# A change to a kernel

A Trainium2 kernel in raw Bass. Each change is traced through the code before it is run; then its result is given, and at the end why.

## The inputs

From the reference program:

~~~python
kernel_name = 'mk_gps_d1_gnn_r8_b8ba03'
~~~

The reference program's inputs, by name, type and shape:

~~~text
x: float32 [6250, 256]
src: int32 [206250]
dst: int32 [206250]
L0_gnn_W: float32 [2, 4, 512, 256]
L0_gnn_envW: float32 [2, 256, 4]
L0_gnn_envb: float32 [2, 4]
L0_mix_w_qkv: float32 [1536, 256]
L0_mix_w_out: float32 [256, 512]
L0_mix_b_out: float32 [256]
L0_ffn_attention_mask: float32 [8, 1, 1, 512]
L0_ffn_wr: float32 [256, 1]
L0_ffn_br: float32 [1]
L0_ffn_w1: float32 [256, 1024]
L0_ffn_b1: float32 [1024]
L0_ffn_w2: float32 [1024, 256]
L0_ffn_b2: float32 [256]
~~~

## The kernel

This version passes the check below. Parts that the changes do not touch are left out, as marked.

~~~python
import concourse.bass as bass
from concourse import mybir
from contextlib import ExitStack
import numpy as np
P = 128
N = 6250
D = 256
E = 206250
TG = 7
NT = TG * TG
NP = NT * P
GR = TG * P
HR = GR // 2
EXPERTS = 4
H = 1024
KV = 1024
HEAD = 64
EPS = 1e-5
F = 2048
BITS, ROW_BITS = 18, 11
EP = 125
EC = E // EP
CB = 13
NODE = (1 << CB) - 1
KEY_BASE = 0x40000000
KEY_PAD = 0x44000000
SPARE = 7168
A_ROWS = SPARE + (1 << (BITS - CB))
TURN = F // P
TURNS = E // F
LAST = -(-(E - TURNS * F) // P)
TOPK = N // 2 - 1
CH = 5
CHUNKS = CH * CH
SLOTS = CHUNKS * P
LIST_SPARE = 4096
FH = CH * P // 2
def before(j, ring):
    if j >= ring:
        return j - ring + 1
    return max(i for i in range(TG) if i % ring == j % ring) - TG + 1
def ge(eng, sem, value, nop=False):
    if not (isinstance(value, int) and value <= 0):
        eng.wait_ge(sem, value)
        if nop and not isinstance(value, int):
            eng.nop(nofuse=True)
def build(nc, x, src, dst, gw, envw, envb, wkv, wq, wo, bo, wr, br, w1, b1, w2, b2, out):
    f32, i32, f16 = mybir.dt.float32, mybir.dt.int32, mybir.dt.float16
    ALU = mybir.AluOpType
    ACT = mybir.ActivationFunctionType
    AX = mybir.AxisListType.X
    ctx = ExitStack()
    with ctx:
        def sb(name, shape, dt):
            return ctx.enter_context(nc.sbuf_tensor(name, shape, dt))
        def sem(name):
            return ctx.enter_context(nc.semaphore(name))
        def sems(name, n):
            return [sem(f"{name}{i}") for i in range(n)]
        def dram(name, shape, dt):
            return nc.dram_tensor(name, shape, dt).ap()
        class Carver:
            def __init__(self, base):
                self.base, self.at = base, 0
            def __call__(self, n, dt=f32):
                a = self.base[:, self.at:self.at + n]
                self.at += n
                assert self.at <= self.base.shape[1]
                return a if dt == f32 else a.bitcast(dt)
        ZW = NT * D
# ... lines 71 to 86 left out
        ones_f = sb("ones_f", [P, P], f32)
        tri = sb("tri", [P, P], f32)
# ... lines 89 to 100 left out
        wcol = sb("wcol", [P, NT], f32)
        bound = sb("bound", [P, 2 * TG], i32)
        ps = ctx.enter_context(nc.psum_tensor("ps", [P, 8, 512], f32))
# ... lines 104 to 134 left out
        xn2 = c(TG * D).rearrange("p (j d) -> p j d", j=TG)
        base = c(TG * D).rearrange("p (j d) -> p j d", j=TG)
        wr_sb, junk = c(D), c(D)
        br_sb = c(1)
# ... lines 139 to 144 left out
        xg = c(CH * D).rearrange("p (j d) -> p j d", j=CH)
        bg = c(CH * D).rearrange("p (j d) -> p j d", j=CH)
        yo = c(CH * D).rearrange("p (j d) -> p j d", j=CH)
        yt = c(2 * D).rearrange("p (j d) -> p j d", j=2)
        fj, fw = c(D), c(CH)
        u_t, cand, t1, take = c(1, i32), c(1, i32), c(1, i32), c(1, i32)
        hits, part = c(NT), c(1)
        gt, eq, cum, tot, scan, sel = c(NT), c(NT), c(NT), c(NT), c(NT), c(NT)
        ntot = c(1)
        nid, slot_i, skip_i = c(NT, i32), c(NT, i32), c(NT, i32)
        pad_ids = c(SLOTS - TOPK, i32)
        idx = c(CHUNKS, i32)
        cur_g, cur_s = c(CH, i32), c(CH, i32)
        A = dram("A", [A_ROWS << CB, 1], f16)
        A_tiles = A[0:NP << CB, :].rearrange("(ct p r) o -> p ct (r o)", p=P, r=NODE + 1)
        zero_rows = zs1[:].rearrange("p t s d -> p (t s d)")[:, 0:NP]
# ... lines 161 to 163 left out
        invd = dram("invd", [1, NP], f32)
        xn2d = dram("xn2d", [NP + P, D], f32)
        d_last, d_carry = dram("d_last", [P, 1], f32), dram("d_carry", [P, 1], f32)
        chosen = dram("chosen", [LIST_SPARE + NP, 1], i32)
        def rows(t):
            return t.rearrange("(n p) d -> p n d", p=P)
        consts = sem("consts")
# ... lines 171 to 174 left out
        zero_made, a_zeroed = sem("zero_made"), sem("a_zeroed")
# ... lines 176 to 189 left out
        w_done, acc_init, acc_done = sem("w_done"), sem("acc_init"), sem("acc_done")
        zn_ready, hi2_done, lo2_done, zn_st = sem("zn_ready"), sem("hi2_done"), sem("lo2_done"), sems("zn_st", 4)
        inv_st, inv_ld, xp_ld = sem("inv_st"), sem("inv_ld"), sems("xp_ld", TG)
        x1_done, var2_ready, std2_ready, end_ready = sem("x1_done"), sem("var2_ready"), sem("std2_ready"), sem("end_ready")
        end_st = sems("end_st", TG)
        wcol_ready, wcol_cut, cand_ready, counted, cnt_read = sem("wcol_ready"), sem("wcol_cut"), sem("cand_ready"), sem("counted"), sem("cnt_read")
        slots_ready, list_st, list_in, pads_st = sem("slots_ready"), sem("list_st"), sem("list_in"), sem("pads_st")
        idx_cp = sem("idx_cp")
        g_in, f_t, f_tc, h_done, h_act, y_done, y_read, yo_ready, y_st = (
            sems("g_in", CH), sem("f_t"), sem("f_tc"), sem("h_done"), sem("h_act"), sem("y_done"), sem("y_read"), sem("yo_ready"), sems("y_st", CH))
        fw_ready = sem("fw_ready")
        NSTEP = [0]
        T_ORDER = [(4, 5), (6,), (0, 1), (2, 3)]
        TB = len(T_ORDER)
        def bank(b, n=1):
            return ps[:, b:b + n, :].rearrange("p b c -> p (b c)")
        ps_sort = bank(0, 4)
# ... lines 207 to 215 left out
        def groups(eng, body, last_apart=False):
            body(0)
            with eng.Fori(1, TG - 1 if last_apart else TG) as g:
                body(g)
            if last_apart:
                body(TG - 1)
        @block.sync
        def _(sp):
# ... lines 224 to 244 left out
            def loads(g):
                for j in range(TG):
                    ge(sp, xn_done, g * TG - TG + j + 1, nop=True)
                    sp.dma_start(x_in[:, j, :], rows(x)[:, g * TG + j, :]).then_inc(x_ld[j], 16)
            def stores(g):
                for j in range(TG):
                    ge(sp, xn_done, g * TG + j + 1, nop=True)
                    sp.dma_start(rows(zd[0])[:, g * TG + j, :], xn[:, j, :]).then_inc(xn_st[j], 16)
                    ge(sp, xT_copied, g * TG + j + 1, nop=True)
                    sp.dma_start(xTd[:, g * TG + j, :], xnT[:, j, :]).then_inc(xT_st[j], 16)
# ... lines 255 to 264 left out
            def mix_loads(g):
                for j in range(TG):
                    ge(sp, xp_ready, g * TG - TG + j + 1, nop=True)
                    if isinstance(g, int) and g == 0:
                        sp.wait_ge(kv_done, NT)
                    sp.dma_start(x_in[:, j, :], rows(x)[:, g * TG + j, :]).then_inc(x_ld[j], 16)
                    sp.dma_start(xnT[:, j, :], xTd[:, g * TG + j, :]).then_inc(x_ld[j], 16)
            def mix_stores(g):
                for j in range(TG):
                    ge(sp, xp_ready, g * TG + j + 1, nop=True)
                    sp.dma_start(rows(xpd)[:, g * TG + j, :], xn[:, j, :]).then_inc(xp_st[j], 16)
# ... lines 276 to 294 left out
                def ends(g):
                    for j in range(TG):
                        ge(sp, end_ready, g * TG + j + 1, nop=True)
                        sp.dma_start(rows(xn2d[0:NP, :])[:, g * TG + j, :], xn2[:, j, :]).then_inc(end_st[j], 16)
                        sp.dma_start(rows(out[0:NP, :])[:, g * TG + j, :], base[:, j, :]).then_inc(end_st[j], 16)
                def z_loads(g, js):
                    for j in js:
                        ge(sp, acc_init, NT * l + g * TG - TG + j + 1, nop=True)
                        sp.dma_start(z_in[:, j, :], rows(zd[l])[:, g * TG + j, :]).then_inc(z_ld[j], 16)
# ... lines 304 to 335 left out
            sp.wait_ge(a_used, 4 * TG * TG)
            sp.wait_ge(w_done, 2 * NT)
            sp.dma_start(w2_sb, w2).then_inc(ffn_in, 16)
            sp.dma_start(b1_sb, b1).then_inc(ffn_in, 16)
            sp.dma_start(b2_sb, b2).then_inc(ffn_in, 16)
            sp.wait_ge(slots_ready, 2)
            sp.dma_start(chosen[TOPK:SLOTS, :].rearrange("s o -> o s"), pad_ids[0:1, :]).then_inc(pads_st, 16)
            sp.dma_start(xn2d[NP:NP + P, :], xn2[:, 0, :]).then_inc(pads_st, 16)
            sp.dma_start(out[NP:NP + P, :], xn2[:, 0, :]).then_inc(pads_st, 16)
            sp.wait_ge(pads_st, 48)
            sp.wait_ge(list_st, 16 * NT)
            sp.dma_start(idx, chosen[0:SLOTS, :].rearrange("(p c) o -> p (c o)", p=P)).then_inc(list_in, 16)
        @block.gpsimd
        def _(pool):
            nc.gpsimd.memset(ones_f[:], 1.0).then_inc(order_in, 1)
            pool.wait_ge(order_in, 1)
            nc.gpsimd.affine_select(out=ident[:], in_=ones_f[:], compare_op=ALU.is_equal, fill=0.0, base=0,
                                    pattern=[[-1, P]], channel_multiplier=1).then_inc(consts, 1)
            nc.gpsimd.iota(qid, pattern=[[0, 1]], base=0, channel_multiplier=1).then_inc(consts, 1)
            nc.gpsimd.iota(pos, pattern=[[1, F]], base=0, channel_multiplier=F,
                           allow_small_or_imprecise_dtypes=True).then_inc(consts, 1)
            nc.gpsimd.iota(same, pattern=[[1, F]], base=0, channel_multiplier=F).then_inc(consts, 1)
            nc.gpsimd.affine_select(out=tri[:], in_=ones_f[:], compare_op=ALU.is_ge, fill=0.0, base=0,
                                    pattern=[[1, P]], channel_multiplier=-1).then_inc(consts, 1)
            pool.wait_ge(a_zeroed, 16 * NT)
            pool.wait_ge(lists_ready, 2)
            by_turn = addr[:].rearrange("p (m q) -> p q m", q=P)
            by_turn_cnt = cnt16[:].rearrange("p (m q) -> p q m", q=P)
            cp = [0]
            def turn(i, s, n=TURN, sem_=None, q=None):
                q = 2 * i + s if q is None else q
                nc.gpsimd.tensor_copy(cur_addr[:, s, 0:n], by_turn[:, q, 0:n]).then_inc(idx_cp, 1)
                nc.gpsimd.tensor_copy(cur_cnt[:, s, 0:n], by_turn_cnt[:, q, 0:n]).then_inc(idx_cp, 1)
                ge(pool, idx_cp, 2 * q + 2, nop=True)
                for m in range(n):
                    nc.gpsimd.indirect_dma_start(A, bass.IndirectOffsetOnAxis(ap=cur_addr[:, s, m:m + 1], axis=0),
                                                 cur_cnt[:, s, m:m + 1], None).then_inc(scat[s] if sem_ is None else sem_, 16)
            def pair(i):
                for s in (0, 1):
                    if not (isinstance(i, int) and i == 0):
                        ge(pool, scat[s], 16 * TURN * i, nop=True)
                        pool.sem_inc(landed, 1)
                    turn(i, s)
            pair(0)
            with pool.Fori(1, TURNS // 2) as i:
                pair(i)
            pool.wait_ge(scat[0], 16 * TURN * (TURNS // 2))
            pool.sem_inc(landed, 1)
            turn(0, 0, LAST, scat[2], TURNS)
            pool.wait_ge(scat[1], 16 * TURN * (TURNS // 2))
            pool.sem_inc(landed, 1)
            pool.wait_ge(scat[2], 16 * LAST)
            pool.sem_inc(landed, 1)
            pool.wait_ge(wcol_ready, 1)
            nc.gpsimd.affine_select(out=wcol[:, NT - 1:NT], in_=wcol[:, NT - 1:NT], compare_op=ALU.is_ge,
                                    fill=-3.0e38, base=N - 1 - (NT - 1) * P, pattern=[[0, 1]],
                                    channel_multiplier=-1).then_inc(wcol_cut, 1)
            nc.gpsimd.iota(nid, pattern=[[P, NT]], base=0, channel_multiplier=1).then_inc(wcol_cut, 1)
            nc.gpsimd.iota(skip_i, pattern=[[P, NT]], base=LIST_SPARE, channel_multiplier=1).then_inc(wcol_cut, 1)
            nc.gpsimd.iota(pad_ids, pattern=[[1, SLOTS - TOPK]], base=NP, channel_multiplier=0).then_inc(wcol_cut, 1)
            pool.wait_ge(slots_ready, 1)
            for t in range(NT):
                nc.gpsimd.indirect_dma_start(chosen, bass.IndirectOffsetOnAxis(ap=slot_i[:, t:t + 1], axis=0),
                                             nid[:, t:t + 1], None).then_inc(list_st, 16)
            pool.wait_ge(list_in, 16)
            for j in range(TG):
                pool.wait_ge(end_st[j], 32 * TG)
            CP0 = 2 * TURNS + 2
            def gathers(g):
                ge(pool, h_done, 16 * g, nop=True)
                ge(pool, yo_ready, CH * g, nop=True)
                nc.gpsimd.tensor_copy(cur_g, idx[:, bass.ds(g * CH, CH)]).then_inc(idx_cp, 1)
                ge(pool, idx_cp, CP0 + 2 * g + 1, nop=True)
                for j in range(CH):
                    nc.gpsimd.indirect_dma_start(xg[:, j, :], None, xn2d,
                                                 bass.IndirectOffsetOnAxis(ap=cur_g[:, j:j + 1], axis=0)).then_inc(g_in[j], 16)
                    nc.gpsimd.indirect_dma_start(bg[:, j, :], None, out,
                                                 bass.IndirectOffsetOnAxis(ap=cur_g[:, j:j + 1], axis=0)).then_inc(g_in[j], 16)
            def scatters(g):
                if not (isinstance(g, int) and g == 0):
                    for j in range(CH):
                        ge(pool, y_st[j], 16 * g, nop=True)
                nc.gpsimd.tensor_copy(cur_s, idx[:, bass.ds(g * CH, CH)]).then_inc(idx_cp, 1)
                ge(pool, idx_cp, CP0 + 2 * g + 2, nop=True)
                for j in range(CH):
                    ge(pool, yo_ready, CH * g + j + 1, nop=True)
                    nc.gpsimd.indirect_dma_start(out, bass.IndirectOffsetOnAxis(ap=cur_s[:, j:j + 1], axis=0),
                                                 yo[:, j, :], None).then_inc(y_st[j], 16)
            gathers(0)
            scatters(0)
            with pool.Fori(1, CH) as g:
                gathers(g)
                scatters(g)
            for j in range(CH):
                pool.wait_ge(y_st[j], 16 * CH)
        @block.scalar
        def _(act):
            act.wait_ge(zero_made, 1)
            with act.Fori(0, NT) as t:
                act.dma_start(A_tiles[:, t, 0:NP], zero_rows).then_inc(a_zeroed, 16)
            a = sum(range(1, ROW_BITS + 1)) % 2
            c = 0
            for k in range(ROW_BITS + 1, BITS + 1):
                for stages in (k - ROW_BITS, ROW_BITS):
                    c += 1
                    act.wait_ge(tposed, 2 * c - 1)
                    nc.scalar.copy(keys[1 - a][:, 0:F // 2], ps_sort[:, 0:F // 2]).then_inc(half_copied, 1)
                    a = (a + 1 + stages) % 2
            act.wait_ge(a_zeroed, 16 * NT)
            def deviations(g):
                act.wait_ge(var_ready, g + 1)
                nc.scalar.activation(std[:], mv[:, :, 1], ACT.Sqrt, bias=eps[:]).then_inc(std_ready, 1)
            def first(g, more=True):
                for s in range(TG + 2):
                    if s == 5 and more:
# ... lines 451 to 483 left out
            for l in range(2):
                def layer(g):
                    G = g + TG * l
# ... lines 487 to 517 left out
                        act.wait_ge(var2_ready, g + 1)
                        nc.scalar.activation(std[:], mv[:, :, 1], ACT.Sqrt, bias=eps[:]).then_inc(std2_ready, 1)
                groups(act, layer)
            def ffn(g):
                for j in range(CH):
                    act.wait_ge(f_t, CH * g + j + 1)
                    nc.scalar.copy(x2T[:, :, j * P:(j + 1) * P],
                                   ps_T[:, j % 2, :].rearrange("p (k r) -> p k r", k=2)).then_inc(f_tc, 1)
                for half in range(2):
                    for m in range(8):
                        q = half * 8 + m
                        act.wait_ge(h_done, 16 * g + q + 1)
                        if q == 0:
                            ge(act, y_done, CH * g)
                        nc.scalar.activation(hT[:, m, half * FH:(half + 1) * FH], bank(q % 2)[:, 0:FH],
                                             ACT.Gelu_apprx_tanh, bias=b1_sb[:, m:m + 1]).then_inc(h_act, 1)
            act.wait_ge(ffn_in, 96)
            ffn(0)
            with act.Fori(1, CH) as g:
                ffn(g)
        @block.vector
        def _(dve):
            base_n, k_n = [0], [0]
            def link(ins):
                k_n[0] += 1
                ins.then_inc(step, 1)
                dve.wait_ge(step, base_n[0] + k_n[0])
            def linked(body, count=TG, last_apart=False):
                start = base_n[0] + k_n[0]
                base_n[0], k_n[0] = start, 0
                body(0)
                per = k_n[0]
                looped = count - 1 if last_apart else count
                with dve.Fori(1, looped) as g:
                    base_n[0], k_n[0] = start + g * per, 0
                    body(g)
                    assert k_n[0] == per
                base_n[0], k_n[0] = start + looped * per, 0
                if last_apart:
                    body(count - 1, False)
            I = lambda ap: ap.bitcast(i32)
# ... lines 559 to 586 left out
            for k in range(1, BITS + 1):
# ... lines 588 to 600 left out
                K = keys[a[0]]
# ... lines 602 to 614 left out
            K = keys[0]
# ... lines 616 to 718 left out
            def mix(g):
                for j in range(TG):
                    n = g * TG + j
                    dve.wait_ge(mix_done, n + 1)
                    ge(dve, xp_st[j], 16 * g)
                    link(nc.vector.tensor_tensor(xn[:, j, :], bank(j % 4)[:, 0:D], x_in[:, j, :], ALU.add))
                    nc.vector.tensor_tensor(xn[:, j, :], xn[:, j, :], bo_sb, ALU.add).then_inc(xp_ready, 1)
            dve.wait_ge(lo_done, NT)
            linked(mix)
            for l in range(2):
                def layer(g):
                    G = g + TG * l
# ... lines 731 to 785 left out
                    if l == 1:
# ... lines 787 to 794 left out
                        for j in range(TG):
                            ge(dve, end_st[j], 32 * g)
                            link(nc.vector.tensor_scalar(xn2[:, j, :], x1[:, j, :], mv[:, j, 0:1], rstd[:, j:j + 1],
                                                         ALU.subtract, ALU.mult))
                            nc.vector.tensor_tensor(base[:, j, :], x1[:, j, :], xn2[:, j, :], ALU.add).then_inc(end_ready, 1)
                            link(nc.vector.tensor_tensor_reduce(junk, xn2[:, j, :], wr_sb, 1.0, 0.0, ALU.mult, ALU.add,
                                                                red[:, 3, j:j + 1]))
                        link(nc.vector.tensor_scalar(wcol[:, bass.ds(g * TG, TG)], red[:, 3, :], br_sb, None, ALU.add))
                linked(layer)
            nc.vector.sem_inc(wcol_ready, 1)
            dve.wait_ge(wcol_cut, 4)
            for j in range(TG):
                dve.wait_ge(end_st[j], 32 * TG)
            link(nc.vector.memset(xn2[:, 0, :], 0.0))
            link(nc.vector.memset(u_t, 0))
            asked = [0]
            def as_float(u, target):
                link(nc.vector.tensor_scalar(t1, u, 31, 0x7FFFFFFF, ALU.arith_shift_right, ALU.bitwise_and))
                link(nc.vector.tensor_tensor(target, t1, u, ALU.bitwise_xor))
                link(nc.vector.tensor_scalar(target, target, -1, None, ALU.bitwise_xor))
            def count(target, op):
                link(nc.vector.tensor_scalar(hits, wcol[:], target.bitcast(f32), None, op, ALU.add, accum_out=part))
                nc.vector.sem_inc(cand_ready, 1)
                asked[0] += 1
                dve.wait_ge(counted, asked[0])
            for b in range(31, -1, -1):
                bit = (1 << b) if b < 31 else -(1 << 31)
                link(nc.vector.tensor_scalar(cand, u_t, bit, None, ALU.bitwise_or))
                as_float(cand, take)
                count(take, ALU.is_ge)
                link(nc.vector.tensor_scalar(t1, bank(5)[:, 0:1], TOPK - 0.5, float(bit), ALU.is_ge, ALU.mult))
                link(nc.vector.tensor_tensor(u_t, u_t, t1, ALU.bitwise_or))
            as_float(u_t, take)
            thr = take.bitcast(f32)
            count(take, ALU.is_gt)
            link(nc.vector.tensor_copy(ntot, bank(5)[:, 0:1]))
            link(nc.vector.tensor_scalar(ntot, ntot, -1.0, float(TOPK), ALU.mult, ALU.add))
            link(nc.vector.tensor_scalar(gt, wcol[:], thr, None, ALU.is_gt))
            link(nc.vector.tensor_scalar(eq, wcol[:], thr, None, ALU.is_equal))
            def ranks(flags, into):
                nc.vector.sem_inc(cand_ready, 1)
                asked[0] += 1
                dve.wait_ge(counted, asked[0])
                link(nc.vector.tensor_copy(tot, bank(6)[:, 64:64 + NT]))
                link(nc.vector.tensor_tensor_scan(scan, tot, tot, 0.0, ALU.add, ALU.bypass))
                link(nc.vector.tensor_tensor(scan, scan, tot, ALU.subtract))
                link(nc.vector.tensor_tensor(into, bank(6)[:, 0:NT], scan, ALU.add))
            ranks(eq, cum)
            link(nc.vector.tensor_scalar(cum, cum, ntot, None, ALU.is_le))
            link(nc.vector.tensor_tensor(eq, eq, cum, ALU.mult))
            link(nc.vector.tensor_tensor(sel, eq, gt, ALU.add))
            ranks(sel, cum)
            link(nc.vector.tensor_scalar(slot_i, cum, -1.0, None, ALU.add))
            link(nc.vector.tensor_scalar(hits, sel, -1.0, 1.0, ALU.mult, ALU.add))
            link(nc.vector.tensor_copy(I(tot), hits))
            link(nc.vector.copy_predicated(slot_i, I(tot), skip_i))
            nc.vector.sem_inc(slots_ready, 2)
            def ffn(g):
                ge(dve, yo_ready, CH * g)
                for j in range(CH):
                    dve.wait_ge(g_in[j], 32 * (g + 1))
                    link(nc.vector.tensor_tensor_reduce(fj, xg[:, j, :], wr_sb, 1.0, 0.0, ALU.mult, ALU.add, fw[:, j:j + 1]))
                link(nc.vector.tensor_scalar(fw, fw, br_sb, None, ALU.add))
                for j in range(CH):
                    dve.wait_ge(y_done, CH * g + j + 1)
                    ge(dve, y_st[j], 16 * g)
                    ge(dve, yo_ready, CH * g + (j - 1 if j >= 2 else 0))
                    nc.vector.tensor_tensor(yt[:, j % 2, :], bank(2 + j % 2)[:, 0:D], b2_sb, ALU.add).then_inc(y_read, 1)
                    dve.wait_ge(y_read, CH * g + j + 1)
                    nc.vector.scalar_tensor_tensor(yo[:, j, :], yt[:, j % 2, :], fw[:, j:j + 1], bg[:, j, :],
                                                   ALU.mult, ALU.add).then_inc(yo_ready, 1)
            dve.wait_ge(ffn_in, 96)
            start = base_n[0] + k_n[0]
            base_n[0], k_n[0] = start, 0
            ffn(0)
            per = k_n[0]
            with dve.Fori(1, CH) as g:
                base_n[0], k_n[0] = start + g * per, 0
                ffn(g)
        @block.tensor
        def _(pe):
            pe.wait_ge(consts, 1)
            a = sum(range(1, ROW_BITS + 1)) % 2
            c = 0
            def turn_over(K):
                pe.wait_ge(order_out, c)
                for m in range(F // P):
                    last = nc.tensor.transpose(ps_sort[:, m * P:(m + 1) * P], K[:, m * P:(m + 1) * P], ident[:])
                    if m % (F // P // 2) == F // P // 2 - 1:
                        last.then_inc(tposed, 1)
            for k in range(ROW_BITS + 1, BITS + 1):
                for stages in (k - ROW_BITS, ROW_BITS):
# ... lines 887 to 946 left out
            for l in range(2):
# ... lines 948 to 951 left out
                def aggregate(g, b, between=None):
                    G = g + TG * l
# ... lines 954 to 969 left out
                def layer(g):
                    G = g + TG * l
# ... lines 972 to 986 left out
                    def experts(j):
                        ge(pe, acc_done, G * TG + before(j, 2))
                        if j == 1:
                            pe.wait_ge(lg_read, G + 1)
                        for b in range(2):
                            q = slice(b * 512, (b + 1) * 512)
                            for i, kc in enumerate((2, 3, 0, 1)):
                                if b == 0 and i == 2:
                                    pe.wait_ge(agg_evac, 4 * G + (2 if j < 3 else 4))
                                w = zT[:, j, (kc - 2) * P:(kc - 1) * P] if kc >= 2 else aggT[:, kc, j * P:(j + 1) * P]
                                last = nc.tensor.matmul(ps_out[j % 2][:, q], w, gw_sb[:, kc, q], start=(i == 0), stop=(i == 3))
                        last.then_inc(w_done, 1)
                    aggregate(g, 0, logits)
                    if isinstance(g, int) and g == 0:
# ... lines 1001 to 1004 left out
                    for j in range(3, TG):
                        experts(j)
                groups(pe, layer)
            def summed(n):
                pe.wait_ge(cand_ready, n)
            for n in range(33):
                summed(n + 1)
                nc.tensor.matmul(bank(5)[:, 0:1], ones_f[:], part, start=True, stop=True).then_inc(counted, 1)
            for n, flags in ((33, eq), (34, sel)):
                summed(n + 1)
                nc.tensor.matmul(bank(6)[:, 0:NT], tri[:], flags, start=True, stop=True)
                nc.tensor.matmul(bank(6)[:, 64:64 + NT], ones_f[:], flags, start=True, stop=True).then_inc(counted, 1)
            pe.wait_ge(ffn_in, 96)
            def ffn(g):
                for j in range(CH):
                    pe.wait_ge(g_in[j], 32 * (g + 1))
                    ge(pe, f_tc, CH * g + (j - 1 if j >= 2 else 0))
                    for kc in range(2):
                        last = nc.tensor.transpose(ps_T[:, j % 2, kc * P:(kc + 1) * P], xg[:, j, kc * P:(kc + 1) * P], ident[:])
                    last.then_inc(f_t, 1)
                pe.wait_ge(f_tc, CH * (g + 1))
                for half in range(2):
                    for m in range(8):
                        q = half * 8 + m
                        ge(pe, h_act, 16 * g + q - 1)
                        for kc in range(2):
                            last = nc.tensor.matmul(bank(q % 2)[:, 0:FH], w1_sb[:, kc, m * P:(m + 1) * P],
                                                    x2T[:, kc, half * FH:(half + 1) * FH], start=(kc == 0), stop=(kc == 1))
                        last.then_inc(h_done, 1)
                for j in range(CH):
                    pe.wait_ge(h_act, 16 * g + (8 if j < 2 else 16))
                    ge(pe, y_read, CH * g + (j - 1 if j >= 2 else 0))
                    for m in range(8):
                        last = nc.tensor.matmul(bank(2 + j % 2)[:, 0:D], hT[:, m, j * P:(j + 1) * P], w2_sb[:, m, :],
                                                start=(m == 0), stop=(m == 7))
                    last.then_inc(y_done, 1)
            ffn(0)
            with pe.Fori(1, CH) as g:
                ffn(g)
def kernel(**inputs):
    import numpy as np
    import concourse.bacc as bacc
    from concourse import mybir
    from concourse.bass_utils import run_bass_kernel_spmd
    def arr(name):
        return np.asarray(inputs[name])
    def pieces(w, n):
        return w.reshape(n, P, -1).transpose(1, 0, 2)
    x = np.zeros((NP, D), np.float32)
    x[:N] = arr("x")
    W = arr("L0_gnn_W")
    wqkv = arr("L0_mix_w_qkv")
    envw = arr("L0_gnn_envW")
    laid = {
        "x": x, "src": arr("src"), "dst": arr("dst"),
        "gw": np.stack([pieces(W[l].transpose(1, 0, 2).reshape(2 * D, EXPERTS * D), 4) for l in range(2)]),
        "envw": envw.reshape(2, 2, P, EXPERTS).transpose(2, 0, 1, 3),
        "envb": np.broadcast_to(arr("L0_gnn_envb")[None], (P, 2, EXPERTS)),
        "wkv": pieces(wqkv[512:].T, 2),
        "wq": pieces(wqkv[:512], 4),
        "wo": pieces(arr("L0_mix_w_out").T, 4),
        "bo": np.broadcast_to(arr("L0_mix_b_out")[None], (P, D)),
        "wr": np.broadcast_to(arr("L0_ffn_wr").reshape(1, D), (P, D)),
        "br": np.broadcast_to(arr("L0_ffn_br").reshape(1, 1), (P, 1)),
        "w1": pieces(arr("L0_ffn_w1"), 2),
        "b1": arr("L0_ffn_b1").reshape(8, P).T,
        "w2": pieces(arr("L0_ffn_w2"), 8),
        "b2": np.broadcast_to(arr("L0_ffn_b2")[None], (P, D)),
    }
    nc = bacc.Bacc("TRN2", target_bir_lowering=False, num_devices=1)
    arrays, args = {}, []
    for name, a in laid.items():
        a = np.ascontiguousarray(a)
        arrays[f"in_{name}"] = a
        args.append(nc.dram_tensor(f"in_{name}", a.shape, mybir.dt.from_np(a.dtype), kind="ExternalInput").ap())
    args.append(nc.dram_tensor("out_0", (NP + P, D), mybir.dt.float32, kind="ExternalOutput").ap())
    build(nc, *args)
    r = run_bass_kernel_spmd(nc, [arrays], core_ids=[0])
    return r.results[0]["out_0"][:N]
~~~

## The check

Each version is built for the chip and then run in the instruction-level simulator with its race detector on. The run must end, and the outputs must be finite and agree with the reference within bounds. A version can fail by a data race, a semaphore race, a deadlock, NaN or inf, wrong values, a read of memory that it has not written, or a refusal by the build. The simulator fills memory that was never written with NaN and refuses most reads of bytes that still belong to an earlier tile.

## Change 1, to the kernel above

~~~diff
--- before.py
+++ after.py
@@ -33,7 +33,7 @@
 CH = 5
 CHUNKS = CH * CH
 SLOTS = CHUNKS * P
-LIST_SPARE = 4096
+DIGIT = 4
 FH = CH * P // 2
 def before(j, ring):
     if j >= ring:
@@ -147,12 +147,19 @@
         yo = c(CH * D).rearrange("p (j d) -> p j d", j=CH)
         yt = c(2 * D).rearrange("p (j d) -> p j d", j=2)
         fj, fw = c(D), c(CH)
-        u_t, cand, t1, take = c(1, i32), c(1, i32), c(1, i32), c(1, i32)
-        hits, part = c(NT), c(1)
+        CN = (1 << DIGIT) - 1
+        u_t, digit, thr_i = c(1, i32), c(1, i32), c(1, i32)
+        ladder, cand, t1 = c(CN, i32), c(CN, i32), c(CN, i32)
+        hits, part, met = c(CN * NT), c(CN), c(CN)
+        digit_f = c(1)
         gt, eq, cum, tot, scan, sel = c(NT), c(NT), c(NT), c(NT), c(NT), c(NT)
         ntot = c(1)
-        nid, slot_i, skip_i = c(NT, i32), c(NT, i32), c(NT, i32)
-        pad_ids = c(SLOTS - TOPK, i32)
+        slot_i, slot_p, slot_c = c(NT, i32), c(NT, i32), c(NT, i32)
+        nid, at_p, at_c = c(NT), c(NT), c(NT)
+        places, chunks = c(P), c(CHUNKS)
+        pads = c(CHUNKS)
+        is_p = c(TG * P).rearrange("p (t r) -> p t r", t=TG), c(TG * P).rearrange("p (t r) -> p t r", t=TG)
+        is_c = c(NT * CHUNKS).rearrange("p (t r) -> p t r", t=NT)
         idx = c(CHUNKS, i32)
         cur_g, cur_s = c(CH, i32), c(CH, i32)
         A = dram("A", [A_ROWS << CB, 1], f16)
@@ -164,7 +171,6 @@
         invd = dram("invd", [1, NP], f32)
         xn2d = dram("xn2d", [NP + P, D], f32)
         d_last, d_carry = dram("d_last", [P, 1], f32), dram("d_carry", [P, 1], f32)
-        chosen = dram("chosen", [LIST_SPARE + NP, 1], i32)
         def rows(t):
             return t.rearrange("(n p) d -> p n d", p=P)
         consts = sem("consts")
@@ -192,12 +198,12 @@
         inv_st, inv_ld, xp_ld = sem("inv_st"), sem("inv_ld"), sems("xp_ld", TG)
         x1_done, var2_ready, std2_ready, end_ready = sem("x1_done"), sem("var2_ready"), sem("std2_ready"), sem("end_ready")
         end_st = sems("end_st", TG)
-        wcol_ready, wcol_cut, cand_ready, counted, cnt_read = sem("wcol_ready"), sem("wcol_cut"), sem("cand_ready"), sem("counted"), sem("cnt_read")
-        slots_ready, list_st, list_in, pads_st = sem("slots_ready"), sem("list_st"), sem("list_in"), sem("pads_st")
+        list_consts, is_p_ready, is_p_used, idx_ready, fj_done = sem("list_consts"), sem("is_p_ready"), sem("is_p_used"), sem("idx_ready"), sem("fj_done")
+        wcol_ready, wcol_cut, cand_ready, counted = sem("wcol_ready"), sem("wcol_cut"), sem("cand_ready"), sem("counted")
         idx_cp = sem("idx_cp")
-        g_in, f_t, f_tc, h_done, h_act, y_done, y_read, yo_ready, y_st = (
-            sems("g_in", CH), sem("f_t"), sem("f_tc"), sem("h_done"), sem("h_act"), sem("y_done"), sem("y_read"), sem("yo_ready"), sems("y_st", CH))
-        fw_ready = sem("fw_ready")
+        xg_in, bg_in, y_st = sems("xg_in", CH), sems("bg_in", CH), sems("y_st", CH)
+        f_t, f_tc, h_done, h_act, y_done, y_read, yo_ready = (
+            sem("f_t"), sem("f_tc"), sem("h_done"), sem("h_act"), sem("y_done"), sem("y_read"), sem("yo_ready"))
         NSTEP = [0]
         T_ORDER = [(4, 5), (6,), (0, 1), (2, 3)]
         TB = len(T_ORDER)
@@ -338,13 +344,6 @@
             sp.dma_start(w2_sb, w2).then_inc(ffn_in, 16)
             sp.dma_start(b1_sb, b1).then_inc(ffn_in, 16)
             sp.dma_start(b2_sb, b2).then_inc(ffn_in, 16)
-            sp.wait_ge(slots_ready, 2)
-            sp.dma_start(chosen[TOPK:SLOTS, :].rearrange("s o -> o s"), pad_ids[0:1, :]).then_inc(pads_st, 16)
-            sp.dma_start(xn2d[NP:NP + P, :], xn2[:, 0, :]).then_inc(pads_st, 16)
-            sp.dma_start(out[NP:NP + P, :], xn2[:, 0, :]).then_inc(pads_st, 16)
-            sp.wait_ge(pads_st, 48)
-            sp.wait_ge(list_st, 16 * NT)
-            sp.dma_start(idx, chosen[0:SLOTS, :].rearrange("(p c) o -> p (c o)", p=P)).then_inc(list_in, 16)
         @block.gpsimd
         def _(pool):
             nc.gpsimd.memset(ones_f[:], 1.0).then_inc(order_in, 1)
@@ -357,7 +356,7 @@
             nc.gpsimd.iota(same, pattern=[[1, F]], base=0, channel_multiplier=F).then_inc(consts, 1)
             nc.gpsimd.affine_select(out=tri[:], in_=ones_f[:], compare_op=ALU.is_ge, fill=0.0, base=0,
                                     pattern=[[1, P]], channel_multiplier=-1).then_inc(consts, 1)
-            pool.wait_ge(a_zeroed, 16 * NT)
+            pool.wait_ge(a_zeroed, 16 * (NT + 2))
             pool.wait_ge(lists_ready, 2)
             by_turn = addr[:].rearrange("p (m q) -> p q m", q=P)
             by_turn_cnt = cnt16[:].rearrange("p (m q) -> p q m", q=P)
@@ -386,46 +385,61 @@
             pool.sem_inc(landed, 1)
             pool.wait_ge(scat[2], 16 * LAST)
             pool.sem_inc(landed, 1)
+            pool.wait_ge(w_done, 2 * NT)
+            nc.gpsimd.iota(nid, pattern=[[P, NT]], base=0, channel_multiplier=1,
+                           allow_small_or_imprecise_dtypes=True).then_inc(list_consts, 1)
+            nc.gpsimd.iota(places, pattern=[[1, P]], base=0, channel_multiplier=0,
+                           allow_small_or_imprecise_dtypes=True).then_inc(list_consts, 1)
+            nc.gpsimd.iota(chunks, pattern=[[1, CHUNKS]], base=0, channel_multiplier=0,
+                           allow_small_or_imprecise_dtypes=True).then_inc(list_consts, 1)
+            nc.gpsimd.iota(ladder, pattern=[[1, CN]], base=1, channel_multiplier=0).then_inc(list_consts, 1)
+            nc.gpsimd.iota(pads, pattern=[[P, CHUNKS]], base=NP - TOPK, channel_multiplier=1,
+                           allow_small_or_imprecise_dtypes=True).then_inc(list_consts, 1)
+            pool.wait_ge(list_consts, 5)
+            nc.gpsimd.affine_select(out=pads, in_=pads, compare_op=ALU.is_ge, fill=0.0, base=-TOPK,
+                                    pattern=[[P, CHUNKS]], channel_multiplier=1).then_inc(list_consts, 1)
             pool.wait_ge(wcol_ready, 1)
             nc.gpsimd.affine_select(out=wcol[:, NT - 1:NT], in_=wcol[:, NT - 1:NT], compare_op=ALU.is_ge,
                                     fill=-3.0e38, base=N - 1 - (NT - 1) * P, pattern=[[0, 1]],
                                     channel_multiplier=-1).then_inc(wcol_cut, 1)
-            nc.gpsimd.iota(nid, pattern=[[P, NT]], base=0, channel_multiplier=1).then_inc(wcol_cut, 1)
-            nc.gpsimd.iota(skip_i, pattern=[[P, NT]], base=LIST_SPARE, channel_multiplier=1).then_inc(wcol_cut, 1)
-            nc.gpsimd.iota(pad_ids, pattern=[[1, SLOTS - TOPK]], base=NP, channel_multiplier=0).then_inc(wcol_cut, 1)
-            pool.wait_ge(slots_ready, 1)
-            for t in range(NT):
-                nc.gpsimd.indirect_dma_start(chosen, bass.IndirectOffsetOnAxis(ap=slot_i[:, t:t + 1], axis=0),
-                                             nid[:, t:t + 1], None).then_inc(list_st, 16)
-            pool.wait_ge(list_in, 16)
             for j in range(TG):
                 pool.wait_ge(end_st[j], 32 * TG)
+            pool.wait_ge(idx_ready, 1)
             CP0 = 2 * TURNS + 2
-            def gathers(g):
-                ge(pool, h_done, 16 * g, nop=True)
-                ge(pool, yo_ready, CH * g, nop=True)
+            def gather(i, rows_, into, j, arrived):
+                nc.gpsimd.indirect_dma_start(into[:, j, :], None, rows_,
+                                             bass.IndirectOffsetOnAxis(ap=i[:, j:j + 1], axis=0)).then_inc(arrived[j], 16)
+            def features(g):
+                ge(pool, f_t, CH * g, nop=True)
+                ge(pool, fj_done, g, nop=True)
+                for j in range(CH):
+                    ge(pool, xg_in[j], 16 * g, nop=True)
+                    ge(pool, bg_in[j], 16 * g, nop=True)
                 nc.gpsimd.tensor_copy(cur_g, idx[:, bass.ds(g * CH, CH)]).then_inc(idx_cp, 1)
-                ge(pool, idx_cp, CP0 + 2 * g + 1, nop=True)
+                ge(pool, idx_cp, CP0 + (1 if isinstance(g, int) and g == 0 else 2 * g), nop=True)
                 for j in range(CH):
-                    nc.gpsimd.indirect_dma_start(xg[:, j, :], None, xn2d,
-                                                 bass.IndirectOffsetOnAxis(ap=cur_g[:, j:j + 1], axis=0)).then_inc(g_in[j], 16)
-                    nc.gpsimd.indirect_dma_start(bg[:, j, :], None, out,
-                                                 bass.IndirectOffsetOnAxis(ap=cur_g[:, j:j + 1], axis=0)).then_inc(g_in[j], 16)
-            def scatters(g):
+                    gather(cur_g, xn2d, xg, j, xg_in)
+            def results(g, more=True):
                 if not (isinstance(g, int) and g == 0):
                     for j in range(CH):
                         ge(pool, y_st[j], 16 * g, nop=True)
                 nc.gpsimd.tensor_copy(cur_s, idx[:, bass.ds(g * CH, CH)]).then_inc(idx_cp, 1)
-                ge(pool, idx_cp, CP0 + 2 * g + 2, nop=True)
+                ge(pool, idx_cp, CP0 + 2 * g + (3 if more else 2), nop=True)
                 for j in range(CH):
                     ge(pool, yo_ready, CH * g + j + 1, nop=True)
                     nc.gpsimd.indirect_dma_start(out, bass.IndirectOffsetOnAxis(ap=cur_s[:, j:j + 1], axis=0),
                                                  yo[:, j, :], None).then_inc(y_st[j], 16)
-            gathers(0)
-            scatters(0)
-            with pool.Fori(1, CH) as g:
-                gathers(g)
-                scatters(g)
+                    if more:
+                        gather(cur_g, out, bg, j, bg_in)
+            features(0)
+            for j in range(CH):
+                gather(cur_g, out, bg, j, bg_in)
+            features(1)
+            results(0)
+            with pool.Fori(1, CH - 1) as g:
+                features(g + 1)
+                results(g)
+            results(CH - 1, False)
             for j in range(CH):
                 pool.wait_ge(y_st[j], 16 * CH)
         @block.scalar
@@ -433,6 +447,8 @@
             act.wait_ge(zero_made, 1)
             with act.Fori(0, NT) as t:
                 act.dma_start(A_tiles[:, t, 0:NP], zero_rows).then_inc(a_zeroed, 16)
+            for rows_ in (xn2d, out):
+                act.dma_start(rows_[NP:NP + P, :], zero_rows.bitcast(f32)[:, 0:D]).then_inc(a_zeroed, 16)
             a = sum(range(1, ROW_BITS + 1)) % 2
             c = 0
             for k in range(ROW_BITS + 1, BITS + 1):
@@ -441,7 +457,7 @@
                     act.wait_ge(tposed, 2 * c - 1)
                     nc.scalar.copy(keys[1 - a][:, 0:F // 2], ps_sort[:, 0:F // 2]).then_inc(half_copied, 1)
                     a = (a + 1 + stages) % 2
-            act.wait_ge(a_zeroed, 16 * NT)
+            act.wait_ge(a_zeroed, 16 * (NT + 2))
             def deviations(g):
                 act.wait_ge(var_ready, g + 1)
                 nc.scalar.activation(std[:], mv[:, :, 1], ACT.Sqrt, bias=eps[:]).then_inc(std_ready, 1)
@@ -518,11 +534,13 @@
                         act.wait_ge(var2_ready, g + 1)
                         nc.scalar.activation(std[:], mv[:, :, 1], ACT.Sqrt, bias=eps[:]).then_inc(std2_ready, 1)
                 groups(act, layer)
-            def ffn(g):
+            def x2_copies(g):
                 for j in range(CH):
                     act.wait_ge(f_t, CH * g + j + 1)
+                    ge(act, h_done, 16 * g)
                     nc.scalar.copy(x2T[:, :, j * P:(j + 1) * P],
                                    ps_T[:, j % 2, :].rearrange("p (k r) -> p k r", k=2)).then_inc(f_tc, 1)
+            def ffn(g, more=True):
                 for half in range(2):
                     for m in range(8):
                         q = half * 8 + m
@@ -531,10 +549,14 @@
                             ge(act, y_done, CH * g)
                         nc.scalar.activation(hT[:, m, half * FH:(half + 1) * FH], bank(q % 2)[:, 0:FH],
                                              ACT.Gelu_apprx_tanh, bias=b1_sb[:, m:m + 1]).then_inc(h_act, 1)
+                if more:
+                    x2_copies(g + 1)
             act.wait_ge(ffn_in, 96)
+            x2_copies(0)
             ffn(0)
-            with act.Fori(1, CH) as g:
+            with act.Fori(1, CH - 1) as g:
                 ffn(g)
+            ffn(CH - 1, False)
         @block.vector
         def _(dve):
             base_n, k_n = [0], [0]
@@ -802,61 +824,75 @@
                         link(nc.vector.tensor_scalar(wcol[:, bass.ds(g * TG, TG)], red[:, 3, :], br_sb, None, ALU.add))
                 linked(layer)
             nc.vector.sem_inc(wcol_ready, 1)
-            dve.wait_ge(wcol_cut, 4)
-            for j in range(TG):
-                dve.wait_ge(end_st[j], 32 * TG)
-            link(nc.vector.memset(xn2[:, 0, :], 0.0))
+            dve.wait_ge(wcol_cut, 1)
+            dve.wait_ge(list_consts, 6)
             link(nc.vector.memset(u_t, 0))
             asked = [0]
-            def as_float(u, target):
-                link(nc.vector.tensor_scalar(t1, u, 31, 0x7FFFFFFF, ALU.arith_shift_right, ALU.bitwise_and))
-                link(nc.vector.tensor_tensor(target, t1, u, ALU.bitwise_xor))
+            def as_float(u, n, target):
+                link(nc.vector.tensor_scalar(t1[:, 0:n], u, 31, 0x7FFFFFFF, ALU.arith_shift_right, ALU.bitwise_and))
+                link(nc.vector.tensor_tensor(target, t1[:, 0:n], u, ALU.bitwise_xor))
                 link(nc.vector.tensor_scalar(target, target, -1, None, ALU.bitwise_xor))
-            def count(target, op):
-                link(nc.vector.tensor_scalar(hits, wcol[:], target.bitcast(f32), None, op, ALU.add, accum_out=part))
+            def summed():
                 nc.vector.sem_inc(cand_ready, 1)
                 asked[0] += 1
                 dve.wait_ge(counted, asked[0])
-            for b in range(31, -1, -1):
-                bit = (1 << b) if b < 31 else -(1 << 31)
-                link(nc.vector.tensor_scalar(cand, u_t, bit, None, ALU.bitwise_or))
-                as_float(cand, take)
-                count(take, ALU.is_ge)
-                link(nc.vector.tensor_scalar(t1, bank(5)[:, 0:1], TOPK - 0.5, float(bit), ALU.is_ge, ALU.mult))
-                link(nc.vector.tensor_tensor(u_t, u_t, t1, ALU.bitwise_or))
-            as_float(u_t, take)
-            thr = take.bitcast(f32)
-            count(take, ALU.is_gt)
-            link(nc.vector.tensor_copy(ntot, bank(5)[:, 0:1]))
-            link(nc.vector.tensor_scalar(ntot, ntot, -1.0, float(TOPK), ALU.mult, ALU.add))
-            link(nc.vector.tensor_scalar(gt, wcol[:], thr, None, ALU.is_gt))
+            w3 = wcol[:].unsqueeze(1).to_broadcast([P, CN, NT])
+            h3 = hits.rearrange("p (c t) -> p c t", c=CN)
+            for b in range(32 - DIGIT, -1, -DIGIT):
+                link(nc.vector.tensor_scalar(cand, ladder, b, None, ALU.logical_shift_left))
+                link(nc.vector.tensor_tensor(cand, cand, u_t.to_broadcast([P, CN]), ALU.bitwise_or))
+                as_float(cand, CN, cand)
+                link(nc.vector.tensor_tensor(h3, w3, cand.bitcast(f32).unsqueeze(2).to_broadcast([P, CN, NT]), ALU.is_ge))
+                link(nc.vector.reduce_sum(part, h3, AX))
+                summed()
+                link(nc.vector.tensor_scalar(met, bank(5)[:, 0:CN], TOPK - 0.5, None, ALU.is_ge, ALU.add, accum_out=digit_f))
+                link(nc.vector.tensor_copy(digit, digit_f))
+                link(nc.vector.tensor_scalar(digit, digit, b, None, ALU.logical_shift_left))
+                link(nc.vector.tensor_tensor(u_t, u_t, digit, ALU.bitwise_or))
+            as_float(u_t, 1, thr_i)
+            thr = thr_i.bitcast(f32)
+            link(nc.vector.tensor_scalar(gt, wcol[:], thr, None, ALU.is_gt, ALU.add, accum_out=part[:, 0:1]))
             link(nc.vector.tensor_scalar(eq, wcol[:], thr, None, ALU.is_equal))
-            def ranks(flags, into):
-                nc.vector.sem_inc(cand_ready, 1)
-                asked[0] += 1
-                dve.wait_ge(counted, asked[0])
+            def offsets():
                 link(nc.vector.tensor_copy(tot, bank(6)[:, 64:64 + NT]))
                 link(nc.vector.tensor_tensor_scan(scan, tot, tot, 0.0, ALU.add, ALU.bypass))
                 link(nc.vector.tensor_tensor(scan, scan, tot, ALU.subtract))
-                link(nc.vector.tensor_tensor(into, bank(6)[:, 0:NT], scan, ALU.add))
-            ranks(eq, cum)
+            summed()
+            link(nc.vector.tensor_scalar(ntot, bank(5)[:, 0:1], -1.0, float(TOPK), ALU.mult, ALU.add))
+            offsets()
+            link(nc.vector.tensor_tensor(cum, bank(6)[:, 0:NT], scan, ALU.add))
             link(nc.vector.tensor_scalar(cum, cum, ntot, None, ALU.is_le))
             link(nc.vector.tensor_tensor(eq, eq, cum, ALU.mult))
             link(nc.vector.tensor_tensor(sel, eq, gt, ALU.add))
-            ranks(sel, cum)
+            summed()
+            offsets()
+            link(nc.vector.tensor_tensor(cum, bank(6)[:, 0:NT], scan, ALU.add))
+            link(nc.vector.tensor_tensor(cum, cum, sel, ALU.mult))
             link(nc.vector.tensor_scalar(slot_i, cum, -1.0, None, ALU.add))
-            link(nc.vector.tensor_scalar(hits, sel, -1.0, 1.0, ALU.mult, ALU.add))
-            link(nc.vector.tensor_copy(I(tot), hits))
-            link(nc.vector.copy_predicated(slot_i, I(tot), skip_i))
-            nc.vector.sem_inc(slots_ready, 2)
+            link(nc.vector.tensor_scalar(slot_p, slot_i, P - 1, None, ALU.bitwise_and))
+            link(nc.vector.tensor_scalar(slot_c, slot_i, 7, None, ALU.arith_shift_right))
+            link(nc.vector.tensor_copy(at_p, slot_p))
+            link(nc.vector.tensor_copy(at_c, slot_c))
+            link(nc.vector.tensor_tensor(is_c, chunks.unsqueeze(1).to_broadcast([P, NT, CHUNKS]),
+                                         at_c.unsqueeze(2).to_broadcast([P, NT, CHUNKS]), ALU.is_equal))
+            link(nc.vector.tensor_tensor(is_c, is_c, nid.unsqueeze(2).to_broadcast([P, NT, CHUNKS]), ALU.mult))
+            for i in range(TG):
+                ge(dve, is_p_used, i - 1)
+                nc.vector.tensor_tensor(is_p[i % 2], places.unsqueeze(1).to_broadcast([P, TG, P]),
+                                        at_p[:, i * TG:(i + 1) * TG].unsqueeze(2).to_broadcast([P, TG, P]),
+                                        ALU.is_equal).then_inc(is_p_ready, 1)
+            dve.wait_ge(is_p_used, TG)
+            nc.vector.tensor_tensor(idx, bank(7)[:, 0:CHUNKS], pads, ALU.add).then_inc(idx_ready, 1)
             def ffn(g):
                 ge(dve, yo_ready, CH * g)
                 for j in range(CH):
-                    dve.wait_ge(g_in[j], 32 * (g + 1))
+                    dve.wait_ge(xg_in[j], 16 * (g + 1))
                     link(nc.vector.tensor_tensor_reduce(fj, xg[:, j, :], wr_sb, 1.0, 0.0, ALU.mult, ALU.add, fw[:, j:j + 1]))
-                link(nc.vector.tensor_scalar(fw, fw, br_sb, None, ALU.add))
+                nc.vector.tensor_scalar(fw, fw, br_sb, None, ALU.add).then_inc(fj_done, 1)
+                dve.wait_ge(fj_done, g + 1)
                 for j in range(CH):
                     dve.wait_ge(y_done, CH * g + j + 1)
+                    dve.wait_ge(bg_in[j], 16 * (g + 1))
                     ge(dve, y_st[j], 16 * g)
                     ge(dve, yo_ready, CH * g + (j - 1 if j >= 2 else 0))
                     nc.vector.tensor_tensor(yt[:, j % 2, :], bank(2 + j % 2)[:, 0:D], b2_sb, ALU.add).then_inc(y_read, 1)
@@ -864,13 +900,7 @@
                     nc.vector.scalar_tensor_tensor(yo[:, j, :], yt[:, j % 2, :], fw[:, j:j + 1], bg[:, j, :],
                                                    ALU.mult, ALU.add).then_inc(yo_ready, 1)
             dve.wait_ge(ffn_in, 96)
-            start = base_n[0] + k_n[0]
-            base_n[0], k_n[0] = start, 0
-            ffn(0)
-            per = k_n[0]
-            with dve.Fori(1, CH) as g:
-                base_n[0], k_n[0] = start + g * per, 0
-                ffn(g)
+            linked(ffn, CH)
         @block.tensor
         def _(pe):
             pe.wait_ge(consts, 1)
@@ -1005,23 +1035,32 @@
                     for j in range(3, TG):
                         experts(j)
                 groups(pe, layer)
-            def summed(n):
-                pe.wait_ge(cand_ready, n)
-            for n in range(33):
-                summed(n + 1)
-                nc.tensor.matmul(bank(5)[:, 0:1], ones_f[:], part, start=True, stop=True).then_inc(counted, 1)
-            for n, flags in ((33, eq), (34, sel)):
-                summed(n + 1)
-                nc.tensor.matmul(bank(6)[:, 0:NT], tri[:], flags, start=True, stop=True)
-                nc.tensor.matmul(bank(6)[:, 64:64 + NT], ones_f[:], flags, start=True, stop=True).then_inc(counted, 1)
+            rounds = 32 // DIGIT
+            for n in range(rounds):
+                pe.wait_ge(cand_ready, n + 1)
+                nc.tensor.matmul(bank(5)[:, 0:CN], ones_f[:], part, start=True, stop=True).then_inc(counted, 1)
+            pe.wait_ge(cand_ready, rounds + 1)
+            nc.tensor.matmul(bank(5)[:, 0:1], ones_f[:], part[:, 0:1], start=True, stop=True)
+            nc.tensor.matmul(bank(6)[:, 0:NT], tri[:], eq, start=True, stop=True)
+            nc.tensor.matmul(bank(6)[:, 64:64 + NT], ones_f[:], eq, start=True, stop=True).then_inc(counted, 1)
+            pe.wait_ge(cand_ready, rounds + 2)
+            nc.tensor.matmul(bank(6)[:, 0:NT], tri[:], sel, start=True, stop=True)
+            nc.tensor.matmul(bank(6)[:, 64:64 + NT], ones_f[:], sel, start=True, stop=True).then_inc(counted, 1)
+            for i in range(TG):
+                pe.wait_ge(is_p_ready, i + 1)
+                for t in range(TG):
+                    last = nc.tensor.matmul(bank(7)[:, 0:CHUNKS], is_p[i % 2][:, t, :], is_c[:, i * TG + t, :],
+                                            start=(i == 0 and t == 0), stop=(i == TG - 1 and t == TG - 1))
+                last.then_inc(is_p_used, 1)
             pe.wait_ge(ffn_in, 96)
-            def ffn(g):
+            def x2_transposes(g):
                 for j in range(CH):
-                    pe.wait_ge(g_in[j], 32 * (g + 1))
+                    pe.wait_ge(xg_in[j], 16 * (g + 1))
                     ge(pe, f_tc, CH * g + (j - 1 if j >= 2 else 0))
                     for kc in range(2):
                         last = nc.tensor.transpose(ps_T[:, j % 2, kc * P:(kc + 1) * P], xg[:, j, kc * P:(kc + 1) * P], ident[:])
                     last.then_inc(f_t, 1)
+            def ffn(g, more=True):
                 pe.wait_ge(f_tc, CH * (g + 1))
                 for half in range(2):
                     for m in range(8):
@@ -1031,6 +1070,8 @@
                             last = nc.tensor.matmul(bank(q % 2)[:, 0:FH], w1_sb[:, kc, m * P:(m + 1) * P],
                                                     x2T[:, kc, half * FH:(half + 1) * FH], start=(kc == 0), stop=(kc == 1))
                         last.then_inc(h_done, 1)
+                if more:
+                    x2_transposes(g + 1)
                 for j in range(CH):
                     pe.wait_ge(h_act, 16 * g + (8 if j < 2 else 16))
                     ge(pe, y_read, CH * g + (j - 1 if j >= 2 else 0))
@@ -1038,9 +1079,11 @@
                         last = nc.tensor.matmul(bank(2 + j % 2)[:, 0:D], hT[:, m, j * P:(j + 1) * P], w2_sb[:, m, :],
                                                 start=(m == 0), stop=(m == 7))
                     last.then_inc(y_done, 1)
+            x2_transposes(0)
             ffn(0)
-            with pe.Fori(1, CH) as g:
+            with pe.Fori(1, CH - 1) as g:
                 ffn(g)
+            ffn(CH - 1, False)
 def kernel(**inputs):
     import numpy as np
     import concourse.bacc as bacc
~~~

### Trace

1. The diff in order.
- Constants: `LIST_SPARE` goes, `DIGIT = 4` comes.
- Carver: new `ladder`, `cand`, `t1`, `hits`, `part`, `met`, `slot_p`, `slot_c`, `at_p`, `at_c`, `places`, `chunks`, `pads`, `is_p` (two), `is_c`; `skip_i` and `pad_ids` go.
- DRAM: `chosen` goes.
- Semaphores: `g_in` splits into `xg_in` and `bg_in`; new `list_consts`, `is_p_ready`, `is_p_used`, `idx_ready`, `fj_done`.
- sync: the list and pad DMAs go.
- gpsimd: `a_zeroed` target rises; constants are made after `w_done`; the FFN becomes `features`/`results`.
- scalar: two zero DMAs for the pad rows; `x2_copies` moves one group ahead.
- vector: 4-bit threshold search, one-hot list, `idx` from bank 7.
- tensor: matching matmuls in banks 5, 6, 7; `x2_transposes` one group ahead.

2. Space. `hits` is 735 words, `is_p` 1792, `is_c` 1225, `places` 128, plus small pieces: roughly 15 KiB per partition more. The carver's base and lines 139 to 144 are left out, so the total cannot be formed. The carver asserts, so an overflow would be a build refusal; nothing printed shows one.

3. Pad rows. `zero_rows` is [128, 6272] and feeds `A` (f16) without a cast; bitcast to f32 it has 3136 columns, and 256 are taken. `xn2d[NP:NP + P]` and `out[NP:NP + P]` are each [128, 256]. Increments total 16*(49+2) = 816. The printed waits on scalar and gpsimd both ask 816, so gpsimd's gathers follow the zeros. Whether an unprinted line waits on `a_zeroed` is not visible.

4. Early constants. gpsimd writes `nid`, `places`, `ladder`, `pads` after `w_done >= 98`, formerly after `wcol_ready`. Could they overlay a buffer that the vector engine still uses in the last group? PE issues 49 `w_done` per layer, so 98 is its last expert matmul. sync loads `w2_sb` after the same count (with `a_used`). The carver's base is left out, so the overlay is not settled; no printed line shows a clash. The in-place select on `pads` waits `list_consts` 5, and the vector engine waits 6: all six increments, a sound count.

5. Threshold search. Rounds b = 28, 24, ..., 0: eight. Round one: `cand` = 1<<28 .. 15<<28, or'ed with `u_t` = 0. `as_float` in place: `t1` is taken from `u` first, then target = t1^u, then ~. For 0x80000000, t1 = 0x7FFFFFFF and the result is 0; for 0x10000000 the result is 0xEFFFFFFF, a large negative float. Order is kept. `h3` is [128,15,49], the sum over X gives `part` [128,15]. Counts fall with the candidate, so the number meeting 3123.5 is the digit; `digit_f` accumulates it, is copied to int, shifted, or'ed. TOPK = 3124. The values are right.

6. Handshake of the search. Every vector write is `link`ed before `summed()`, so the increment, though sequencer-only, follows completed work. PE waits 1..8, then 9, then 10; the vector engine asks 1..10. `part` is rewritten only after `counted`. For 9, only the last of three matmuls increments; the Trainium skill on TensorE states that matmuls complete in program order, so banks 5 and 6 are both ready. Bank 6 is rewritten at 10 only after linked reads. The two start groups in bank 6 use disjoint columns and neither accumulates further, so clearing the bits harms nothing.

7. List. `cum*sel - 1` gives slots 0..3123, or -1 for an unchosen node; -1>>7 = -1 matches no chunk, so its `is_c` row is zero. `slot_p = slot & 127`, and the matmul over partitions gives node id at [place, chunk], summed over 49 columns with `start` only on the first. The slot is now chunk*128 + place. `pads` holds NP - TOPK + slot, kept when slot - 3124 >= 0: slots 3124..3199 give rows NP..NP+75, inside the 128 pad rows. Elsewhere bank 7 alone supplies the id. Written as i32 into `idx`. Each f32 sum has one nonzero term.

8. `is_p` ring: trip 0 and 1 have targets -1 and 0, skipped; trip 2 waits `is_p_used` 1; trip 6 waits 5. PE increments after the seventh matmul of trip i. `dve.wait_ge(is_p_used, TG)` then covers all 49 before bank 7 is read. No gap here.

9. gpsimd copy counts. `CP0` = 202. `features(0)` 1, `features(1)` 2, `results(0)` 3, `features(2)` 4, `results(1)` 5, ..., `features(4)` 8, `results(3)` 9, `results(4, False)` 10. Targets: 1, 2g, 2g+3, last 2*4+2 = 10. Each matches.

10. Does anything wait in a circle? `features(1)` needs `f_t` 5, `fj_done` 1, `xg_in` 16, `bg_in` 16: all from group 0 before any y. PE's `x2_transposes(1)` needs `xg_in` 32 from it. Its j = 2 needs `f_tc` 6, from scalar's `x2_copies(1)` after the 16 gelus of group 0, whose `h_done` PE has already issued. Then PE does y(0), and `results(0)` follows `yo_ready`. Middle trip g = 2: `features(3)` needs `f_t` 15 (PE issued it before y(1)) and `fj_done` 3, which comes after yo of group 1, whose `bg` was gathered in `results(0)`. Last: PE's g = 3 does transposes of group 4, fed by `features(4)`; `ffn(4, False)` needs no more. No circle.

11. Reuse. `xg`: overwritten after `f_t` and `fj_done`, the latter on an op after linked readers. `cur_g`: `xg_in` and `bg_in` at 16*g show its DMAs done. `bg[j]`: regathered after `yo_ready` CH*g+j+1, its reader's own increment. `x2T`: `ge(act, h_done, 16 * g)` inside `x2_copies(g)`. `hT`: `y_done` CH*g. `fw`: `yo_ready` CH*g at the top. `yo[j]`: `y_st[j]` 16*g.

12. `out` is gathered for group g+1 while scatters of group g are in flight. Can rows meet? Slots are unique and pad rows distinct, so chunk g and chunk g+1 name different rows. In the old order too, `gathers(g)` read `out` after `yo_ready` without `y_st`.

13. PSUM banks. `x2_transposes(g+1)` now overlaps gelu reads of banks 0, 1 and possibly reads of banks 2, 3. `ps_T`'s banks are left out. The old FFN waited `yo_ready` before gathering, so it does not prove separation. Against the scalar copies, `f_tc` orders each slot of `ps_T`. This remains unseen, not found faulty.

14. Removed waits. sync's `pads_st` and `list_st` served `chosen` and the pad rows, now gone. The vector engine's `end_st` wait guarded the `xn2` memset, also gone; gpsimd still waits `end_st` before gathering. `ffn_in` at 96 is unchanged.

15. Weighing: the printed counts, values and reuse all hold. The riskiest new access is the regather of `bg[j]`, closed by `ge(pool, yo_ready, CH * g + j + 1, nop=True)`. What remains is unseen: carver room, the early constants' overlay and `ps_T`'s banks. A pass is expected; a data race is the likeliest alternative.

Verdict before the run: it passes the check (chance of passing: 71 in 100).

### Result

The version passed the check.

## Why change 1 passed

A near version failed with a semaphore race:

~~~text
SemaphoreRace: DVE (I-5590) waits for semaphore $234 g_in0 >= 16, which can be met by Pool (I-1669) (incremented it to 16) and also by Pool (I-1684) (incremented it to 32): on hardware the wait may pass after either.
~~~

From that version to this one:

~~~diff
--- before.py
+++ after.py
@@ -202,6 +202,7 @@
         wcol_ready, wcol_cut, cand_ready, counted = sem("wcol_ready"), sem("wcol_cut"), sem("cand_ready"), sem("counted")
         idx_cp = sem("idx_cp")
-        g_in, f_t, f_tc, h_done, h_act, y_done, y_read, yo_ready, y_st = (
-            sems("g_in", CH), sem("f_t"), sem("f_tc"), sem("h_done"), sem("h_act"), sem("y_done"), sem("y_read"), sem("yo_ready"), sems("y_st", CH))
+        xg_in, bg_in, y_st = sems("xg_in", CH), sems("bg_in", CH), sems("y_st", CH)
+        f_t, f_tc, h_done, h_act, y_done, y_read, yo_ready = (
+            sem("f_t"), sem("f_tc"), sem("h_done"), sem("h_act"), sem("y_done"), sem("y_read"), sem("yo_ready"))
         NSTEP = [0]
         T_ORDER = [(4, 5), (6,), (0, 1), (2, 3)]
@@ -406,16 +407,17 @@
             pool.wait_ge(idx_ready, 1)
             CP0 = 2 * TURNS + 2
-            def gather(i, rows_, into, j):
+            def gather(i, rows_, into, j, arrived):
                 nc.gpsimd.indirect_dma_start(into[:, j, :], None, rows_,
-                                             bass.IndirectOffsetOnAxis(ap=i[:, j:j + 1], axis=0)).then_inc(g_in[j], 16)
+                                             bass.IndirectOffsetOnAxis(ap=i[:, j:j + 1], axis=0)).then_inc(arrived[j], 16)
             def features(g):
                 ge(pool, f_t, CH * g, nop=True)
                 ge(pool, fj_done, g, nop=True)
                 for j in range(CH):
-                    ge(pool, g_in[j], 32 * g, nop=True)
+                    ge(pool, xg_in[j], 16 * g, nop=True)
+                    ge(pool, bg_in[j], 16 * g, nop=True)
                 nc.gpsimd.tensor_copy(cur_g, idx[:, bass.ds(g * CH, CH)]).then_inc(idx_cp, 1)
-                ge(pool, idx_cp, CP0 + 2 * g + 1, nop=True)
+                ge(pool, idx_cp, CP0 + (1 if isinstance(g, int) and g == 0 else 2 * g), nop=True)
                 for j in range(CH):
-                    gather(cur_g, xn2d, xg, j)
+                    gather(cur_g, xn2d, xg, j, xg_in)
             def results(g, more=True):
                 if not (isinstance(g, int) and g == 0):
@@ -429,8 +431,8 @@
                                                  yo[:, j, :], None).then_inc(y_st[j], 16)
                     if more:
-                        gather(cur_g, out, bg, j)
+                        gather(cur_g, out, bg, j, bg_in)
             features(0)
             for j in range(CH):
-                gather(cur_g, out, bg, j)
+                gather(cur_g, out, bg, j, bg_in)
             features(1)
             results(0)
@@ -885,5 +887,5 @@
                 ge(dve, yo_ready, CH * g)
                 for j in range(CH):
-                    dve.wait_ge(g_in[j], 32 * g + 16)
+                    dve.wait_ge(xg_in[j], 16 * (g + 1))
                     link(nc.vector.tensor_tensor_reduce(fj, xg[:, j, :], wr_sb, 1.0, 0.0, ALU.mult, ALU.add, fw[:, j:j + 1]))
                 nc.vector.tensor_scalar(fw, fw, br_sb, None, ALU.add).then_inc(fj_done, 1)
@@ -891,5 +893,5 @@
                 for j in range(CH):
                     dve.wait_ge(y_done, CH * g + j + 1)
-                    dve.wait_ge(g_in[j], 32 * (g + 1))
+                    dve.wait_ge(bg_in[j], 16 * (g + 1))
                     ge(dve, y_st[j], 16 * g)
                     ge(dve, yo_ready, CH * g + (j - 1 if j >= 2 else 0))
@@ -1054,5 +1056,5 @@
             def x2_transposes(g):
                 for j in range(CH):
-                    pe.wait_ge(g_in[j], 32 * g + 16)
+                    pe.wait_ge(xg_in[j], 16 * (g + 1))
                     ge(pe, f_tc, CH * g + (j - 1 if j >= 2 else 0))
                     for kc in range(2):
~~~

The easiest place to break is the split of one arrival count in two. The kernel before the change put both gathers of group g on `g_in[j]` and waited for `32 * (g + 1)`, which only both can meet. Now features and residual rows arrive separately, and the features are used first.

The near version kept one semaphore and waited `dve.wait_ge(g_in[j], 32 * g + 16)`. Its message names the pair: the wait for 16 can be met by I-1669 or by I-1684, so `xg` could be read before its own gather had fully landed. That rule comes from the message; the Trainium skill's page on DMA agrees that DMAs in flight on one semaphore can fill each other's count.

Here `gather(cur_g, xn2d, xg, j, xg_in)` and `gather(cur_g, out, bg, j, bg_in)` count apart, and the readers wait for `16 * (g + 1)` of their own. The next increment cannot come early: `features(g + 1)` waits for `f_t`, `fj_done`, `xg_in` and `bg_in`, and the next `bg` gather follows `yo_ready` at `CH * g + j + 1`.

The near version also asked `CP0 + 2 * g + 1` in `features`: 205 at g = 1, with 204 copies issued. That would likely hang (not run). The new target is 204.

The trace in hindsight. The forecast was right. Steps 9 to 11 carry it: copy targets 1, 2, 3, 4 up to 10, no circle, and each buffer's reuse guarded. They give the right ordering lines, but no step asks whether two DMAs could meet one wait; step 1 only notes that `g_in` "splits into `xg_in` and `bg_in`". Step 7 is false in "Each f32 sum has one nonzero term": the 76 pad slots, 3124 to 3199, have none, which is why `pads` supplies their rows. Step 1 lists `cand`, `t1`, `hits` and `part` as new, but the diff only widens them. Step 13's "possibly reads of banks 2, 3" cannot happen: `x2_transposes(g + 1)` needs `xg_in` from `features(g + 1)`, which waits for `fj_done` at g + 1, after every read of those banks up to group g - 1, and the y matmuls of group g come later on the tensor engine. Steps 2, 4 and 13 left open the carver's room, the overlay of the early constants and the banks of `ps_T`, all on left-out lines. The pass settles that the build fits and that the checker finds no clash there; it settles nothing about the chip.

To carry over. When a wait for two DMAs on one semaphore is split so that one arrival is used earlier, check that every increment that a partial count does not include is ordered after the wait or after the intended DMA's increment, and recount the targets of index copies whose order changed.
